# A change to a kernel

A Trainium2 kernel in Tile. Each change is traced through the code before it is run; then its result is given, and at the end why.

## The inputs

The reference program's inputs, by name, type and shape:

~~~text
x: float32 [6250, 256]
src: int32 [100000]
dst: int32 [100000]
edge_attr_32: float32 [100000, 32]
L0_gnn_gamma: float32 [256]
L0_gnn_beta: float32 [256]
L0_gnn_W_l: float32 [256, 256]
L0_gnn_b_l: float32 [256]
L0_gnn_W_r: float32 [256, 256]
L1_gnn_Wq: float32 [256, 256]
L1_gnn_bq: float32 [256]
L1_gnn_Wk: float32 [256, 256]
L1_gnn_bk: float32 [256]
L1_gnn_Wv: float32 [256, 256]
L1_gnn_bv: float32 [256]
L1_gnn_Wo: float32 [256, 256]
L1_gnn_bo: float32 [256]
L2_gnn_W0: float32 [256, 256]
L2_gnn_a_src0: float32 [4, 64]
L2_gnn_a_dst0: float32 [4, 64]
L2_gnn_b0: float32 [256]
L2_gnn_W1: float32 [256, 256]
L2_gnn_a_src1: float32 [4, 64]
L2_gnn_a_dst1: float32 [4, 64]
L2_gnn_b1: float32 [256]
L3_gnn_W_l: float32 [256, 256]
L3_gnn_b_l: float32 [256]
L3_gnn_W_r: float32 [256, 256]
L3_gnn_W_ln: float32 [256, 256]
~~~

## The kernel

This version passes the check below.

~~~python
from contextlib import ExitStack
import concourse.bass as bass
import concourse.tile as tile
from concourse import mybir
from concourse._compat import with_exitstack
F32 = mybir.dt.float32
I32 = mybir.dt.int32
AF = mybir.ActivationFunctionType
ALU = mybir.AluOpType
AX = mybir.AxisListType
ENG = mybir.EngineType
P = 128
EPS = 1e-5
LOW = -3.0e38
def broadcast_rows(v, n):
    return bass.AP(tensor=v.tensor, offset=v.offset, ap=[[0, P], [1, n]])
@with_exitstack
def gnn_stack_kernel(ctx: ExitStack, tc: tile.TileContext, ins, out):
    nc = tc.nc
    x_in = ins["x"]
    N, D = x_in.shape
    (E,) = ins["src"].shape
    assert D == 2 * P
    NB = -(-N // P)
    LAST = N - (NB - 1) * P
    EP = max(p for p in range(1, P + 1) if E % p == 0)
    EC = E // EP
    NCH = (E + NB * (P - 1)) // P
    DK = D // P
    const = ctx.enter_context(tc.tile_pool(name="const", bufs=1))
    dram = ctx.enter_context(tc.tile_pool(name="dram", bufs=1, space=bass.MemoryType.DRAM))
    diff = const.tile([P, P], F32, name="diff")
    nc.gpsimd.iota(diff, pattern=[[1, P]], base=0, channel_multiplier=-1, allow_small_or_imprecise_dtypes=True)
    iota = const.tile([P, P], F32, name="iota")
    nc.gpsimd.iota(iota, pattern=[[1, P]], base=0, channel_multiplier=0, allow_small_or_imprecise_dtypes=True)
    ident = const.tile([P, P], F32, name="ident")
    nc.vector.tensor_scalar(ident, diff, 0.0, None, op0=ALU.is_equal)
    ones = const.tile([P, P], F32, name="ones")
    nc.vector.memset(ones, 1.0)
    low = const.tile([P, 1], F32, name="low")
    nc.vector.memset(low, LOW)
    zero_row = const.tile([1, 2 * D], F32, name="zero_row")
    nc.vector.memset(zero_row, 0.0)
    x_sb = const.tile([P, NB, D], F32, name="x_sb")
    nc.vector.memset(x_sb[:, NB - 1, :], 0.0)
    nc.sync.dma_start(out=x_sb[:, : NB - 1, :], in_=x_in[: (NB - 1) * P, :].rearrange("(b p) d -> p b d", p=P))
    nc.sync.dma_start(out=x_sb[:LAST, NB - 1, :], in_=x_in[(NB - 1) * P :, :])
    stats = const.tile([P, NB, 2], F32, name="stats")
    rstd = const.tile([P, NB, 1], F32, name="rstd")
    rdeg = const.tile([P, NB, 1], F32, name="rdeg")
    def take_stats(pool, b):
        bn = pool.tile([P, nc.vector.BN_STATS_DIM], F32, name="bn")
        nc.vector.bn_stats(bn, x_sb[:, b, :])
        nc.vector.bn_aggr(stats[:, b, :], bn)
    def finish_stats(pool):
        v = pool.tile([P, NB, 1], F32, name="ln_v")
        t = pool.tile([P, NB, 1], F32, name="ln_t")
        nc.vector.tensor_scalar(v, stats[:, :, 1:2], EPS, None, op0=ALU.add)
        nc.scalar.activation(t, v, AF.Sqrt)
        nc.vector.reciprocal(rstd, t)
        nc.vector.tensor_mul(t, rstd, rstd)
        nc.vector.tensor_mul(t, t, v)
        nc.vector.tensor_scalar(t, t, -0.5, 1.5, op0=ALU.mult, op1=ALU.add)
        nc.vector.tensor_mul(rstd, rstd, t)
    def normalise(o, b):
        nc.vector.tensor_scalar(
            o, x_sb[:, b, :], stats[:, b, 0:1], rstd[:, b, :], op0=ALU.subtract, op1=ALU.mult
        )
    def load_weight(pool, w, name):
        t = pool.tile([P, DK, D], F32, name=name)
        nc.sync.dma_start(out=t, in_=w.rearrange("(k p) n -> p k n", p=P))
        return t
    def load_row(pool, v, name):
        t = pool.tile([P, D], F32, name=name)
        if len(v.shape) == 2:
            v = v.rearrange("h c -> (h c)")
        nc.sync.dma_start(out=t, in_=broadcast_rows(v, D))
        return t
    def transposed(work, psum, a, name="aT"):
        pt = psum.tile([P, DK, P], F32, name="pt")
        for k in range(DK):
            nc.tensor.transpose(pt[:, k, :], a[:, k * P : (k + 1) * P], ident)
        aT = work.tile([P, DK, P], F32, name=name)
        nc.scalar.copy(aT, pt)
        return aT
    def product(ps, pairs):
        n = len(pairs) * DK
        i = 0
        for aT, w in pairs:
            for k in range(DK):
                nc.tensor.matmul(ps, aT[:, k, :], w[:, k, :], start=(i == 0), stop=(i == n - 1))
                i += 1
    def sort_edges(key, other, name):
        table = dram.tile([P * NCH, 2], I32, name=f"edges_{name}")
        blocks = dram.tile([1, NCH], I32, name=f"blocks_{name}")
        with tc.tile_pool(name=f"sort_{name}", bufs=1) as pool, tc.tile_pool(
            name=f"sortw_{name}", bufs=2
        ) as work, tc.tile_pool(name=f"sortp_{name}", bufs=1, space=bass.MemoryType.PSUM) as psum:
            pad = pool.tile([P, NCH, 2], I32, name="pad")
            nc.gpsimd.memset(pad[:, :, 0:1], NB * P)
            nc.gpsimd.memset(pad[:, :, 1:2].bitcast(F32), -1.0)
            nc.sync.dma_start(out=table.rearrange("(p c) t -> p (c t)", p=P), in_=pad.rearrange("p c t -> p (c t)"))
            k_i = pool.tile([EP, EC], I32, name="k_i")
            o_i = pool.tile([EP, EC], I32, name="o_i")
            nc.sync.dma_start(out=k_i, in_=key.rearrange("(p c) -> p c", p=EP))
            nc.sync.dma_start(out=o_i, in_=other.rearrange("(p c) -> p c", p=EP))
            t_i = pool.tile([EP, EC], I32, name="t_i")
            blk = pool.tile([EP, EC], F32, name="blk")
            entry = pool.tile([EP, EC, 2], I32, name="entry")
            nc.vector.tensor_single_scalar(t_i, k_i, 7, op=ALU.arith_shift_right)
            nc.vector.tensor_copy(blk, t_i)
            nc.vector.tensor_single_scalar(t_i, k_i, P - 1, op=ALU.bitwise_and)
            nc.vector.tensor_copy(entry[:, :, 1].bitcast(F32), t_i)
            nc.vector.tensor_copy(entry[:, :, 0], o_i)
            cnt = pool.tile([EP, NB], F32, name="cnt")
            for b in range(NB):
                hot = work.tile([EP, EC], F32, name="hot")
                nc.vector.tensor_scalar(
                    hot, blk, float(b), None, op0=ALU.is_equal, op1=ALU.add, accum_out=cnt[:, b : b + 1]
                )
            before = pool.tile([P, P], F32, name="before")
            nc.vector.tensor_scalar(before, diff, 0.0, None, op0=ALU.is_gt)
            upto = pool.tile([P, P], F32, name="upto")
            nc.vector.tensor_scalar(upto, diff, 0.0, None, op0=ALU.is_ge)
            p_off = psum.tile([EP, NB], F32, name="p_off")
            nc.tensor.matmul(p_off, before[:EP, :EP], cnt, start=True, stop=True)
            p_tot = psum.tile([P, NB], F32, name="p_tot")
            nc.tensor.matmul(p_tot, ones[:EP, :], cnt, start=True, stop=True)
            p_col = psum.tile([NB, 1], F32, name="p_col")
            nc.tensor.matmul(p_col, cnt, ones[:EP, 0:1], start=True, stop=True)
            def chunks_of(total, shape, tag):
                i = pool.tile(shape, I32, name=f"{tag}_i")
                f = pool.tile(shape, F32, name=f"{tag}_f")
                nc.vector.tensor_scalar(i, total, float(P - 1), None, op0=ALU.add)
                nc.vector.tensor_single_scalar(i, i, 7, op=ALU.arith_shift_right)
                nc.vector.tensor_copy(f, i)
                return f
            row = chunks_of(p_tot, [P, NB], "row")
            upto_row = pool.tile([P, NB], F32, name="upto_row")
            zeros = pool.tile([P, NB], F32, name="zeros")
            nc.vector.memset(zeros, 0.0)
            nc.vector.tensor_tensor_scan(upto_row, row, zeros, 0.0, ALU.add, ALU.add)
            first = pool.tile([P, NB], F32, name="first")
            nc.vector.tensor_sub(first, upto_row, row)
            nc.vector.tensor_scalar(first, first, float(P), -1.0, op0=ALU.mult, op1=ALU.add)
            nc.vector.tensor_add(first[:EP, :], first[:EP, :], p_off)
            col = chunks_of(p_col, [NB, 1], "col")
            p_end = psum.tile([NB, 1], F32, name="p_end")
            nc.tensor.matmul(p_end, upto[:NB, :NB], col, start=True, stop=True)
            end = pool.tile([NB, 1], F32, name="end")
            nc.vector.tensor_copy(end, p_end)
            chunk_id = pool.tile([NB, NCH], F32, name="chunk_id")
            nc.gpsimd.iota(
                chunk_id, pattern=[[1, NCH]], base=0, channel_multiplier=0, allow_small_or_imprecise_dtypes=True
            )
            nc.vector.tensor_scalar(chunk_id, chunk_id, end, None, op0=ALU.is_ge)
            blocks_sb = pool.tile([1, NCH], I32, name="blocks_sb")
            for c0 in range(0, NCH, 512):
                c1 = min(NCH, c0 + 512)
                p_blk = psum.tile([1, 512], F32, name="p_blk")
                nc.tensor.matmul(p_blk[:, : c1 - c0], ones[:NB, 0:1], chunk_id[:, c0:c1], start=True, stop=True)
                nc.vector.tensor_scalar(
                    blocks_sb[:, c0:c1], p_blk[:, : c1 - c0], float(NB - 1), None, op0=ALU.min
                )
            nc.sync.dma_start(out=blocks, in_=blocks_sb)
            place = pool.tile([EP, EC], F32, name="place")
            nc.vector.memset(place, 0.0)
            zrow = pool.tile([EP, EC], F32, name="zrow")
            nc.vector.memset(zrow, 0.0)
            for b in range(NB):
                hot_i = work.tile([EP, EC], I32, name="hot_i")
                nc.vector.tensor_scalar(hot_i, blk, float(b), None, op0=ALU.is_equal)
                run = work.tile([EP, EC], F32, name="run")
                nc.vector.tensor_tensor_scan(run, hot_i, zrow, first[:EP, b : b + 1], ALU.add, ALU.add)
                nc.vector.copy_predicated(place, hot_i, run)
            place_i = pool.tile([EP, EC], I32, name="place_i")
            nc.vector.tensor_copy(place_i, place)
            at = pool.tile([EP, EC], I32, name="at")
            nc.vector.tensor_single_scalar(t_i, place_i, P - 1, op=ALU.bitwise_and)
            nc.vector.tensor_single_scalar(place_i, place_i, 7, op=ALU.arith_shift_right)
            nc.vector.scalar_tensor_tensor(at, t_i, float(NCH), place_i, op0=ALU.mult, op1=ALU.add)
            for c in range(EC):
                s = nc.gpsimd.indirect_dma_start(
                    out=table[:, :],
                    out_offset=bass.IndirectOffsetOnAxis(ap=at[:, c : c + 1], axis=0),
                    in_=entry[:, c, :],
                    in_offset=None,
                )
                tc.declare_no_dep(s.ins, group=f"scatter_{name}", reason="each edge has a row of its own")
                tc.add_to_no_dep_group(f"scatter_{name}", s.ins)
        return table, blocks
    def node_table(width, name):
        table = dram.tile([NB * P + 1, width], F32, name=name)
        nc.sync.dma_start(out=table[NB * P :, :], in_=zero_row[:, :width])
        return table
    def load_edges(pool, edges):
        table, blocks = edges
        entry = pool.tile([P, NCH, 2], I32, name="entry")
        nc.sync.dma_start(out=entry.rearrange("p c t -> p (c t)"), in_=table.rearrange("(p c) t -> p (c t)", p=P))
        blk = pool.tile([1, NCH], I32, name="blk")
        nc.sync.dma_start(out=blk, in_=blocks)
        return entry, blk
    def block_of(blk, c, engines):
        return nc.values_load(
            blk[0:1, c : c + 1],
            engines=engines,
            min_val=0,
            max_val=NB - 1,
            skip_runtime_bounds_check_because="a count of blocks, clamped to the last one on the chip",
        )
    def gather(pool, table, entry, c, width):
        g = pool.tile([P, width], F32, name="g")
        nc.gpsimd.indirect_dma_start(
            out=g[:, :],
            out_offset=None,
            in_=table[:, :],
            in_offset=bass.IndirectOffsetOnAxis(ap=entry[:, c, 0:1], axis=0),
        )
        return g
    def one_hot(pool, entry, c):
        st = pool.tile([P, P], F32, name="st")
        nc.vector.tensor_scalar(st, iota, entry[:, c, 1:2].bitcast(F32), None, op0=ALU.is_equal)
        return st
    def mean_pass(name, entry, blk, table, acc, degree):
        W = D + 1 if degree else D
        with tc.tile_pool(name=f"{name}_g", bufs=8) as gp, tc.tile_pool(name=f"{name}_w", bufs=4) as wp, tc.tile_pool(
            name=f"{name}_p", bufs=4, space=bass.MemoryType.PSUM
        ) as psum:
            for c in range(NCH):
                g = gather(gp, table, entry, c, D)
                st = one_hot(wp, entry, c)
                ps = psum.tile([P, W], F32, name="ps")
                nc.tensor.matmul(ps[:, :D], st, g, start=True, stop=True)
                if degree:
                    nc.tensor.matmul(ps[:, D:], st, ones[:, 0:1], start=True, stop=True)
                b = block_of(blk, c, (ENG.DVE,))
                a = acc[:, bass.ds(b, 1), :].rearrange("p a d -> p (a d)")
                nc.vector.tensor_add(a, a, ps)
    def attention_pass(name, entry, blk, table, acc, top, H, width, score, per_node, value):
        C = D // H
        Q = per_node.shape[-1]
        deep = 2 if H * P * 4 > nc.PSUM_BANK_SIZE_BYTES else 3
        with tc.tile_pool(name=f"{name}_g", bufs=8) as gp, tc.tile_pool(name=f"{name}_w", bufs=2) as wp, tc.tile_pool(
            name=f"{name}_s", bufs=5
        ) as sp, tc.tile_pool(name=f"{name}_p", bufs=deep, space=bass.MemoryType.PSUM) as psum, tc.tile_pool(
            name=f"{name}_pm", bufs=2, space=bass.MemoryType.PSUM
        ) as psum_m:
            live = {}
            def fetch(c):
                g = gather(gp, table, entry, c, width)
                st = one_hot(sp, entry, c)
                bank = psum.tile([P, 512], F32, name="bank")
                nc.tensor.transpose(bank[:, :P], st, ident)
                s_ne = sp.tile([P, P], F32, name="s_ne")
                nc.scalar.copy(s_ne, bank[:, :P])
                off = wp.tile([P, P], F32, name="off")
                nc.scalar.activation(off, st, AF.Identity, bias=low, scale=-LOW)
                b = block_of(blk, c, (ENG.DVE, ENG.PE))
                live[c] = dict(g=g, st=st, s_ne=s_ne, off=off, b=b, p_q=bank[:, P : P + Q])
            def scores(c):
                v = live[c]
                nc.tensor.matmul(
                    v["p_q"], v["s_ne"], per_node[:, bass.ds(v["b"], 1), :].rearrange("p a q -> p (a q)"),
                    start=True, stop=True,
                )
                v["s"] = score(sp, v["g"], v["p_q"])
            def maxima(c):
                v = live[c]
                masked = wp.tile([P, H, P], F32, name="masked")
                p_m = psum_m.tile([P, H, P], F32, name="p_m")
                for h in range(H):
                    nc.scalar.activation(masked[:, h, :], v["off"], AF.Identity, bias=v["s"][:, h : h + 1])
                    nc.tensor.transpose(p_m[:, h, :], masked[:, h, :], ident)
                m = sp.tile([P, H], F32, name="m")
                nc.vector.tensor_reduce(m, p_m, AX.X, ALU.max)
                t = top[:, bass.ds(v["b"], 1), :].rearrange("p a h -> p (a h)")
                nc.vector.tensor_max(m, m, t)
                fade = sp.tile([P, H], F32, name="fade")
                nc.vector.tensor_sub(fade, t, m)
                nc.vector.tensor_copy(t, m)
                nc.scalar.activation(fade, fade, AF.Exp)
                v["m"], v["fade"] = m, fade
            def weights(c):
                v = live[c]
                bank = psum.tile([P, 512], F32, name="bank_o")
                p_t = bank[:, D + H : D + 2 * H]
                nc.tensor.matmul(p_t, v["s_ne"], v["m"], start=True, stop=True)
                d = sp.tile([P, H, 1], F32, name="d")
                nc.vector.tensor_sub(d.rearrange("p h o -> p (h o)"), v["s"], p_t)
                msg = wp.tile([P, H, C + 1], F32, name="msg")
                nc.scalar.activation(msg[:, :, C:], d, AF.Exp)
                v["msg"], v["p_o"] = msg, bank[:, : D + H]
            def sums(c):
                v = live.pop(c)
                msg = v["msg"]
                nc.vector.tensor_mul(msg[:, :, :C], value(v["g"]), msg[:, :, C:].to_broadcast([P, H, C]))
                nc.tensor.matmul(v["p_o"], v["st"], msg.rearrange("p h c -> p (h c)"), start=True, stop=True)
                a = acc[:, bass.ds(v["b"], 1), :, :].rearrange("p a h c -> p (a h) c")
                old = wp.tile([P, H, C + 1], F32, name="old")
                nc.vector.tensor_mul(old, a, v["fade"][:, :, None].to_broadcast([P, H, C + 1]))
                nc.vector.tensor_add(a, old, v["p_o"].rearrange("p (h c) -> p h c", h=H))
            steps = [fetch, scores, maxima, weights, sums]
            for c in range(NCH + len(steps) - 1):
                for i, step in enumerate(steps):
                    if 0 <= c - i < NCH:
                        step(c - i)
    by_dst = sort_edges(ins["dst"], ins["src"], "dst")
    h_table = node_table(D, "h_table")
    with tc.tile_pool(name="l0", bufs=1) as pool, tc.tile_pool(name="l0w", bufs=3) as work, tc.tile_pool(
        name="l0p", bufs=2, space=bass.MemoryType.PSUM
    ) as psum:
        gamma = load_row(pool, ins["L0_gnn_gamma"], "gamma")
        beta = load_row(pool, ins["L0_gnn_beta"], "beta")
        for b in range(NB):
            take_stats(work, b)
        finish_stats(pool)
        for b in range(NB):
            h = work.tile([P, D], F32, name="h")
            normalise(h, b)
            nc.vector.tensor_mul(h, h, gamma)
            nc.vector.tensor_add(h, h, beta)
            nc.scalar.activation(h, h, AF.Relu)
            nc.sync.dma_start(out=h_table[b * P : (b + 1) * P, :], in_=h)
        acc = pool.tile([P, NB, D + 1], F32, name="acc")
        nc.vector.memset(acc, 0.0)
        entry, blk = load_edges(pool, by_dst)
        mean_pass("l0e", entry, blk, h_table, acc, True)
        w_l = load_weight(pool, ins["L0_gnn_W_l"], "w_l")
        w_r = load_weight(pool, ins["L0_gnn_W_r"], "w_r")
        b_l = load_row(pool, ins["L0_gnn_b_l"], "b_l")
        nc.vector.tensor_scalar(rdeg, acc[:, :, D:], 1.0, None, op0=ALU.max)
        nc.vector.reciprocal(rdeg, rdeg)
        for b in range(NB):
            h = work.tile([P, D], F32, name="h")
            nc.sync.dma_start(out=h, in_=h_table[b * P : (b + 1) * P, :])
            agg = work.tile([P, D], F32, name="agg")
            nc.vector.tensor_scalar(agg, acc[:, b, :D], rdeg[:, b, :], None, op0=ALU.mult)
            aT = transposed(work, psum, agg)
            hT = transposed(work, psum, h, "hT")
            ps = psum.tile([P, D], F32, name="ps")
            product(ps, [(aT, w_l), (hT, w_r)])
            o = work.tile([P, D], F32, name="o")
            nc.vector.tensor_add(o, ps, b_l)
            nc.vector.tensor_add(x_sb[:, b, :], x_sb[:, b, :], o)
            take_stats(work, b)
        finish_stats(pool)
        for b in range(NB):
            normalise(x_sb[:, b, :], b)
    by_src = sort_edges(ins["src"], ins["dst"], "src")
    H1 = 8
    C1 = D // H1
    kv_table = node_table(2 * D, "kv_table")
    with tc.tile_pool(name="l1", bufs=1) as pool:
        q_sb = pool.tile([P, NB, D], F32, name="q_sb")
        with tc.tile_pool(name="l1a", bufs=1) as wpool, tc.tile_pool(name="l1aw", bufs=2) as work, tc.tile_pool(
            name="l1ap", bufs=2, space=bass.MemoryType.PSUM
        ) as psum:
            w = {k: load_weight(wpool, ins[f"L1_gnn_W{k}"], f"w_{k}") for k in "qkv"}
            bias = {k: load_row(wpool, ins[f"L1_gnn_b{k}"], f"b_{k}") for k in "qkv"}
            for b in range(NB):
                xT = transposed(work, psum, x_sb[:, b, :])
                kv = work.tile([P, 2, D], F32, name="kv")
                for k, o in (("q", q_sb[:, b, :]), ("k", kv[:, 0, :]), ("v", kv[:, 1, :])):
                    ps = psum.tile([P, D], F32, name=f"ps_{k}")
                    product(ps, [(xT, w[k])])
                    nc.vector.tensor_add(o, ps, bias[k])
                nc.scalar.mul(q_sb[:, b, :], q_sb[:, b, :], C1**-0.5)
                nc.sync.dma_start(out=kv_table[b * P : (b + 1) * P, :], in_=kv.rearrange("p a d -> p (a d)"))
        acc = pool.tile([P, NB, H1, C1 + 1], F32, name="acc")
        nc.vector.memset(acc, 0.0)
        top = pool.tile([P, NB, H1], F32, name="top")
        nc.vector.memset(top, LOW)
        entry, blk = load_edges(pool, by_src)
        def score1(sp, g, p_q):
            prod = sp.tile([P, H1, C1], F32, name="prod")
            nc.vector.tensor_mul(
                prod, g[:, :D].rearrange("p (h c) -> p h c", h=H1), p_q.rearrange("p (h c) -> p h c", h=H1)
            )
            s = sp.tile([P, H1], F32, name="s")
            nc.vector.tensor_reduce(s, prod, AX.X, ALU.add)
            return s
        attention_pass(
            "l1e", entry, blk, kv_table, acc, top, H1, 2 * D, score1, q_sb,
            lambda g: g[:, D:].rearrange("p (h c) -> p h c", h=H1),
        )
        with tc.tile_pool(name="l1b", bufs=1) as wpool, tc.tile_pool(name="l1bw", bufs=3) as work, tc.tile_pool(
            name="l1bp", bufs=2, space=bass.MemoryType.PSUM
        ) as psum:
            w_o = load_weight(wpool, ins["L1_gnn_Wo"], "w_o")
            b_o = load_row(wpool, ins["L1_gnn_bo"], "b_o")
            for b in range(NB):
                rden = work.tile([P, H1, 1], F32, name="rden")
                nc.vector.tensor_scalar(rden, acc[:, b, :, C1:], 1e-30, None, op0=ALU.max)
                nc.vector.reciprocal(rden, rden)
                a = work.tile([P, H1, C1], F32, name="a")
                nc.vector.tensor_mul(a, acc[:, b, :, :C1], rden.to_broadcast([P, H1, C1]))
                aT = transposed(work, psum, a.rearrange("p h c -> p (h c)"))
                ps = psum.tile([P, D], F32, name="ps")
                product(ps, [(aT, w_o)])
                o = work.tile([P, D], F32, name="o")
                nc.vector.tensor_add(o, ps, b_o)
                nc.vector.tensor_add(x_sb[:, b, :], x_sb[:, b, :], o)
                take_stats(work, b)
            finish_stats(wpool)
            for b in range(NB):
                normalise(x_sb[:, b, :], b)
    H2 = 4
    C2 = D // H2
    with tc.tile_pool(name="l2", bufs=1) as pool:
        acc = pool.tile([P, NB, H2, C2 + 1], F32, name="acc")
        top = pool.tile([P, NB, H2], F32, name="top")
        a_dst = pool.tile([P, NB, H2], F32, name="a_dst")
        a_src = pool.tile([P, NB, H2], F32, name="a_src")
        entry, blk = load_edges(pool, by_dst)
        def normalised(work, b, bias):
            rden = work.tile([P, H2, 1], F32, name="rden")
            nc.vector.reciprocal(rden, acc[:, b, :, C2:])
            g = work.tile([P, H2, C2], F32, name="gat")
            nc.vector.tensor_mul(g, acc[:, b, :, :C2], rden.to_broadcast([P, H2, C2]))
            g = g.rearrange("p h c -> p (h c)")
            nc.vector.tensor_add(g, g, bias)
            nc.scalar.activation(g, g, AF.Gelu)
            return g
        def leaky(pool_, s, name):
            r = pool_.tile(list(s.shape), F32, name=name)
            nc.vector.scalar_tensor_tensor(r, s, 0.2, s, op0=ALU.mult, op1=ALU.max)
            return r
        def score2(sp, g, p_q):
            e = sp.tile([P, H2], F32, name="e")
            nc.vector.tensor_add(e, g[:, D:], p_q)
            return leaky(sp, e, "s")
        for i in range(2):
            hs_table = node_table(D + H2, f"hs_table{i}")
            with tc.tile_pool(name=f"l2{i}a", bufs=1) as wpool, tc.tile_pool(name=f"l2{i}w", bufs=3) as work, tc.tile_pool(
                name=f"l2{i}p", bufs=2, space=bass.MemoryType.PSUM
            ) as psum:
                w = load_weight(wpool, ins[f"L2_gnn_W{i}"], "w")
                v_src = load_row(wpool, ins[f"L2_gnn_a_src{i}"], "v_src")
                v_dst = load_row(wpool, ins[f"L2_gnn_a_dst{i}"], "v_dst")
                b0 = load_row(wpool, ins["L2_gnn_b0"], "b0") if i else None
                for b in range(NB):
                    aT = transposed(work, psum, normalised(work, b, b0) if i else x_sb[:, b, :])
                    ps = psum.tile([P, D], F32, name="ps")
                    product(ps, [(aT, w)])
                    hs = work.tile([P, D + H2], F32, name="hs")
                    nc.scalar.copy(hs[:, :D], ps)
                    nc.scalar.copy(acc[:, b, :, :C2], ps.rearrange("p (h c) -> p h c", h=H2))
                    for v, o in ((v_src, a_src[:, b, :]), (v_dst, a_dst[:, b, :])):
                        t = work.tile([P, H2, C2], F32, name="t")
                        nc.vector.tensor_mul(t.rearrange("p h c -> p (h c)"), hs[:, :D], v)
                        nc.vector.tensor_reduce(o, t, AX.X, ALU.add)
                    nc.vector.tensor_copy(hs[:, D:], a_src[:, b, :])
                    nc.sync.dma_start(out=hs_table[b * P : (b + 1) * P, :], in_=hs)
                nc.vector.memset(acc[:, :, :, C2:], 1.0)
                nc.vector.tensor_add(a_src, a_src, a_dst)
                nc.vector.scalar_tensor_tensor(
                    top.rearrange("p b h -> p (b h)"), a_src.rearrange("p b h -> p (b h)"), 0.2,
                    a_src.rearrange("p b h -> p (b h)"), op0=ALU.mult, op1=ALU.max,
                )
            attention_pass(
                f"l2{i}e", entry, blk, hs_table, acc, top, H2, D + H2, score2, a_dst,
                lambda g: g[:, :D].rearrange("p (h c) -> p h c", h=H2),
            )
        with tc.tile_pool(name="l2b", bufs=1) as wpool, tc.tile_pool(name="l2bw", bufs=3) as work:
            b1 = load_row(wpool, ins["L2_gnn_b1"], "b1")
            for b in range(NB):
                g = normalised(work, b, b1)
                nc.vector.tensor_add(x_sb[:, b, :], x_sb[:, b, :], g)
                take_stats(work, b)
            finish_stats(wpool)
            for b in range(NB):
                normalise(x_sb[:, b, :], b)
    x_table = node_table(D, "x_table")
    nc.sync.dma_start(out=x_table[: NB * P, :].rearrange("(b p) d -> p b d", p=P), in_=x_sb)
    with tc.tile_pool(name="l3", bufs=1) as pool, tc.tile_pool(name="l3w", bufs=3) as work, tc.tile_pool(
        name="l3p", bufs=1, space=bass.MemoryType.PSUM
    ) as psum:
        acc = pool.tile([P, NB, D], F32, name="acc")
        nc.vector.memset(acc, 0.0)
        entry, blk = load_edges(pool, by_dst)
        mean_pass("l3e", entry, blk, x_table, acc, False)
        w_l = load_weight(pool, ins["L3_gnn_W_l"], "w_l")
        w_r = load_weight(pool, ins["L3_gnn_W_r"], "w_r")
        w_ln = load_weight(pool, ins["L3_gnn_W_ln"], "w_ln")
        b_l = load_row(pool, ins["L3_gnn_b_l"], "b_l")
        for b in range(NB):
            agg = work.tile([P, D], F32, name="agg")
            nc.vector.tensor_scalar(agg, acc[:, b, :], rdeg[:, b, :], None, op0=ALU.mult)
            aT = transposed(work, psum, agg)
            xT = transposed(work, psum, x_sb[:, b, :], "xT")
            ps = psum.tile([P, D], F32, name="ps")
            product(ps, [(aT, w_l), (xT, w_r)])
            s = work.tile([P, D], F32, name="s")
            nc.vector.tensor_add(s, ps, b_l)
            nc.scalar.activation(s, s, AF.Relu)
            sT = transposed(work, psum, s, "sT")
            ps2 = psum.tile([P, D], F32, name="ps2")
            product(ps2, [(sT, w_ln)])
            o = work.tile([P, D], F32, name="o")
            nc.vector.tensor_add(o, ps2, x_sb[:, b, :])
            nc.vector.scalar_tensor_tensor(x_sb[:, b, :], o, 0.0, x_sb[:, b, :], op0=ALU.max, op1=ALU.add)
            take_stats(work, b)
        finish_stats(pool)
        for b in range(NB):
            o = work.tile([P, D], F32, name="o")
            normalise(o, b)
            n = P if b < NB - 1 else LAST
            nc.sync.dma_start(out=out[b * P : b * P + n, :], in_=o[:n, :])
_TRANSPOSED = ("L0_gnn_W_l", "L0_gnn_W_r", "L3_gnn_W_l", "L3_gnn_W_r", "L3_gnn_W_ln")
def kernel(**inputs):
    import numpy as np
    import concourse.bacc as bacc
    from concourse.bass_utils import run_bass_kernel_spmd
    nc = bacc.Bacc("TRN2", target_bir_lowering=False, num_devices=1)
    arrays, args = {}, {}
    for name, a in inputs.items():
        if name == "edge_attr_32":
            continue
        a = np.asarray(a)
        a = np.ascontiguousarray(a.T if name in _TRANSPOSED else a)
        arrays[f"in_{name}"] = a
        args[name] = nc.dram_tensor(f"in_{name}", a.shape, mybir.dt.from_np(a.dtype), kind="ExternalInput").ap()
    out = nc.dram_tensor("out_x", inputs["x"].shape, F32, kind="ExternalOutput").ap()
    with tile.TileContext(nc) as tc:
        gnn_stack_kernel(tc, args, out)
    r = run_bass_kernel_spmd(nc, [arrays], core_ids=[0])
    return r.results[0]["out_x"]
~~~

## The check

Each version is built for the chip and then run in the instruction-level simulator with its race detector on. The run must end, and the outputs must be finite and agree with the reference within bounds. A version can fail by a data race, a semaphore race, a deadlock, NaN or inf, wrong values, a read of memory that it has not written, or a refusal by the build. The simulator fills memory that was never written with NaN and refuses most reads of bytes that still belong to an earlier tile. Tile gives a tile its slot at its first write; tiles of one tag take their slots in the order in which the code first writes them, while other ready work may be reordered; a deadlock over slots is found when the kernel is built.

## Change 1, to the kernel above

~~~diff
--- before.py
+++ after.py
@@ -10,6 +10,7 @@
 AX = mybir.AxisListType
 ENG = mybir.EngineType
 P = 128
+GROUP = 4
 EPS = 1e-5
 LOW = -3.0e38
 def broadcast_rows(v, n):
@@ -200,14 +201,15 @@
         blk = pool.tile([1, NCH], I32, name="blk")
         nc.sync.dma_start(out=blk, in_=blocks)
         return entry, blk
-    def block_of(blk, c, engines):
-        return nc.values_load(
-            blk[0:1, c : c + 1],
+    def blocks_of(blk, c, engines):
+        _, got = nc.values_load_multi_w_load_instructions(
+            blk[0:1, c : min(c + GROUP, NCH)],
             engines=engines,
             min_val=0,
             max_val=NB - 1,
             skip_runtime_bounds_check_because="a count of blocks, clamped to the last one on the chip",
         )
+        return got
     def gather(pool, table, entry, c, width):
         g = pool.tile([P, width], F32, name="g")
         nc.gpsimd.indirect_dma_start(
@@ -223,7 +225,7 @@
         return st
     def mean_pass(name, entry, blk, table, acc, degree):
         W = D + 1 if degree else D
-        with tc.tile_pool(name=f"{name}_g", bufs=8) as gp, tc.tile_pool(name=f"{name}_w", bufs=4) as wp, tc.tile_pool(
+        with ExitStack() as ctx2, tc.tile_pool(name=f"{name}_g", bufs=8) as gp, tc.tile_pool(name=f"{name}_w", bufs=4) as wp, tc.tile_pool(
             name=f"{name}_p", bufs=4, space=bass.MemoryType.PSUM
         ) as psum:
             for c in range(NCH):
@@ -233,14 +235,16 @@
                 nc.tensor.matmul(ps[:, :D], st, g, start=True, stop=True)
                 if degree:
                     nc.tensor.matmul(ps[:, D:], st, ones[:, 0:1], start=True, stop=True)
-                b = block_of(blk, c, (ENG.DVE,))
+                if c % GROUP == 0:
+                    at = blocks_of(blk, c, (ENG.DVE,))
+                b = at[c % GROUP]
                 a = acc[:, bass.ds(b, 1), :].rearrange("p a d -> p (a d)")
                 nc.vector.tensor_add(a, a, ps)
     def attention_pass(name, entry, blk, table, acc, top, H, width, score, per_node, value):
         C = D // H
         Q = per_node.shape[-1]
         deep = 2 if H * P * 4 > nc.PSUM_BANK_SIZE_BYTES else 3
-        with tc.tile_pool(name=f"{name}_g", bufs=8) as gp, tc.tile_pool(name=f"{name}_w", bufs=2) as wp, tc.tile_pool(
+        with ExitStack() as ctx2, tc.tile_pool(name=f"{name}_g", bufs=8) as gp, tc.tile_pool(name=f"{name}_w", bufs=2) as wp, tc.tile_pool(
             name=f"{name}_s", bufs=5
         ) as sp, tc.tile_pool(name=f"{name}_p", bufs=deep, space=bass.MemoryType.PSUM) as psum, tc.tile_pool(
             name=f"{name}_pm", bufs=2, space=bass.MemoryType.PSUM
@@ -255,7 +259,9 @@
                 nc.scalar.copy(s_ne, bank[:, :P])
                 off = wp.tile([P, P], F32, name="off")
                 nc.scalar.activation(off, st, AF.Identity, bias=low, scale=-LOW)
-                b = block_of(blk, c, (ENG.DVE, ENG.PE))
+                if c % GROUP == 0:
+                    live["at"] = blocks_of(blk, c, (ENG.DVE, ENG.PE))
+                b = live["at"][c % GROUP]
                 live[c] = dict(g=g, st=st, s_ne=s_ne, off=off, b=b, p_q=bank[:, P : P + Q])
             def scores(c):
                 v = live[c]
@@ -290,20 +296,23 @@
                 msg = wp.tile([P, H, C + 1], F32, name="msg")
                 nc.scalar.activation(msg[:, :, C:], d, AF.Exp)
                 v["msg"], v["p_o"] = msg, bank[:, : D + H]
-            def sums(c):
-                v = live.pop(c)
+            def products(c):
+                v = live[c]
                 msg = v["msg"]
                 nc.vector.tensor_mul(msg[:, :, :C], value(v["g"]), msg[:, :, C:].to_broadcast([P, H, C]))
                 nc.tensor.matmul(v["p_o"], v["st"], msg.rearrange("p h c -> p (h c)"), start=True, stop=True)
+            def sums(c):
+                v = live.pop(c)
                 a = acc[:, bass.ds(v["b"], 1), :, :].rearrange("p a h c -> p (a h) c")
                 old = wp.tile([P, H, C + 1], F32, name="old")
                 nc.vector.tensor_mul(old, a, v["fade"][:, :, None].to_broadcast([P, H, C + 1]))
                 nc.vector.tensor_add(a, old, v["p_o"].rearrange("p (h c) -> p h c", h=H))
-            steps = [fetch, scores, maxima, weights, sums]
-            for c in range(NCH + len(steps) - 1):
-                for i, step in enumerate(steps):
-                    if 0 <= c - i < NCH:
-                        step(c - i)
+            steps = ((fetch, 0), (scores, 1), (maxima, 2), (weights, 3), (products, 3), (sums, 4))
+            ctx2.enter_context(tc.manual_schedule())
+            for c in range(NCH + 4):
+                for step, lag in steps:
+                    if 0 <= c - lag < NCH:
+                        step(c - lag)
     by_dst = sort_edges(ins["dst"], ins["src"], "dst")
     h_table = node_table(D, "h_table")
     with tc.tile_pool(name="l0", bufs=1) as pool, tc.tile_pool(name="l0w", bufs=3) as work, tc.tile_pool(
~~~

### Trace

1. The hunks in the diff's order.
   - `GROUP = 4`: a new constant.
   - `block_of` becomes `blocks_of`, which loads `blk[0:1, c : min(c + GROUP, NCH)]` in one call and returns a list of values.
   - `mean_pass`: `ExitStack() as ctx2` is added, and `at` is loaded when `c % GROUP == 0` and indexed by `c % GROUP`.
   - `attention_pass` opening: `ctx2` is entered before the pools.
   - `fetch`: `live["at"]` is loaded once per four chunks for DVE and PE.
   - `sums` is split into `products` (the multiply and the PE matmul into `p_o`) and `sums` (`old`, then the add into `acc`).
   - Driver: lags 0, 1, 2, 3, 3, 4, and `tc.manual_schedule()` entered before the loop. Tags touched in `attention_pass`: `g`; `off`, `masked`, `msg`, `old` in `wp`; `st`, `s_ne`, `s`, `m`, `fade`, `d`, and `prod` or `e` of the score function, in `sp`; `bank`, `bank_o`, `p_m` in PSUM.

2. Indices of the grouped load. At c = 0 the slice is 0:4; chunks 0 to 3 use entries 0 to 3. At c = 4 it is 4:8. If NCH = 4k + 2, the last load at 4k covers 4k:4k+2, and only entries 0 and 1 are asked for. No index runs off the list. The bytes come from `nc.sync.dma_start(out=blk, in_=blocks)`, which fills all NCH columns. The values were clamped by `float(NB - 1), None, op0=ALU.min`, so 0 to NB-1 holds for every entry.

3. Can a later group replace a value still needed? At trip 4, `fetch(4)` puts a new list in `live["at"]`, while `maxima(2)` and `sums(0)` still use older values. Each chunk's record stores its own `b=b`, taken from the old list, so the Python side is right. How the helper allocates registers is not printed; about eight values overlap on DVE. No printed line shows a clash. The string key `"at"` cannot collide with integer keys, and `live.pop(c)` never removes it.

4. The `mean_pass` loop. `ctx2` is empty there and does nothing. `at` is assigned at c = 0 before `at[0]` is read. The local name is separate from the `at` tile of `sort_edges`. This pass still has the ordinary scheduler. It closes.

5. Data flow of the split. In trip 3, `weights(0)` sets `v["msg"]` and `v["p_o"]`, then `products(0)` reads both; tuple order puts weights first. In trip 4, `sums(0)` pops the record after `products(0)` used it in trip 3. The last trips: for the final chunk L = NCH-1, products runs at trip L+3 and sums at L+4 = NCH+3, the last value of `range(NCH + 4)`. All chunks finish.
   The running maximum and the sum keep chunk order: `maxima` updates `top` in order, and `sums` applies each chunk's `fade` in order. The values are unaltered.

6. PSUM space. H = 8: `p_m` is 8·128·4 = 4096 B, two banks, times 2 slots = 4; `bank` and `bank_o` with deep = 2 take 4; the total is 8. H = 4: `p_m` takes 2, the other two take 6; the total is 8. The diff alters none of it.
   In `bank_o`, `p_t` at D+H and `p_o` at 0 share a bank. `weights` opens and closes its matmul group, and `products` then uses `start=True`. A start clears written-bits, not data, and the two columns ranges are disjoint, as the Trainium skill's PSUM page states. No accumulation is broken.

7. What does `manual_schedule` do to slots? Its body is not printed. The name, and the driver rewritten with explicit lags beside it, indicate that the code's order becomes the order on each engine. Without it, other ready work may overtake an instruction that waits for a slot. The slots are therefore counted with the code's order as the engine order.

8. Slots that close under that order.
   - `bank`: written in trip c, last read (`p_q`) by `scores(c)` in trip c+1. `fetch(c+2)` comes in trip c+2, so 2 slots suffice.
   - `bank_o`: written in trip c+3, read by `sums(c)` in c+4; the third tile comes in c+5. Two suffice.
   - `st` and `s_ne`: written in c, last read in c+3; five slots cover trips c to c+4.
   - `s`: c+1 to c+3. `m`: c+2 to c+3. `fade`: c+2 to c+4. Five each.
   - `masked`: lives within one trip. `msg`: written and consumed in trip c+3. `old`: within one trip. Two each.
   - `g`: written in c, last read in c+3; eight slots.

9. Another tag is `off`, in `wp` with `bufs=2`. The writer is `nc.scalar.activation(off, st, AF.Identity, bias=low, scale=-LOW)` in `fetch(c)`, lag 0. The readers are `nc.scalar.activation(masked[:, h, :], v["off"], ...)` in `maxima(c)`, lag 2.
   - Trip 0: `off(0)` takes slot 0.
   - Trip 1: `off(1)` takes slot 1.
   - Trip 2: the tuple begins with `fetch(2)`, whose `off(2)` needs slot 0. Slot 0 is free only after all eight `masked` activations of `maxima(0)`. Those come later in the same trip, after `scores(1)`.

   Does another engine free slot 0? No: both the writer and the readers are on ScalarE. With the code's order kept on ScalarE, as step 7 takes it, nothing behind the waiting activation can start. `off(2)` waits for `maxima(0)`, and `maxima(0)` stands behind `off(2)`. The cycle is closed.

10. Does the former version have the same count? Its loop also called `fetch` before `maxima` in a trip, with the same two `off` slots. There the scheduler could hold `off(2)` back and run `maxima(0)` first. The difference is only the freedom to reorder, which `manual_schedule` removes. The slot count was left at 2, while the written order needs three live tiles.

11. Does the cycle need a particular shape? It needs three chunks. NCH = (E + NB·127)//128, and a stack with several blocks and many edges has more than that. Every head count meets it, first in the `l1e` pass with H1 = 8.

12. Exit order: `ctx2` leaves after the pools, so the pools close while the mode still holds. What that means is not printed, and no fault is drawn from it.

13. Weighing. The grouped load, the split and the PSUM banks hold. The `off` tag needs three slots in the written order and has two, on one in-order engine, on every schedule that keeps that order. The one reservation is that the body of `manual_schedule` is unseen. The forecast is a deadlock over the `off` slots, found when the kernel is built, at the third fetch of the first attention pass.

Verdict before the run: it deadlocks (chance of passing: 12 in 100).

### Result

The version deadlocked.

~~~text
DeadlockException: Deadlock detected!
Tile off_18750 (needed by I-18751, InstActivation from kernel.py::261) is waiting for a slot of tag 'off' (without tag= or offset=, a tile's tag is its name) of pool 'l1e_w' (bufs=2); all of that tag's slots are held by off_18711, off_18733.
Tile g_19054 (needed by I-19057, InstDMACopy from kernel.py::215) is waiting for a slot of tag 'g' (without tag= or offset=, a tile's tag is its name) of pool 'l1e_g' (bufs=8); all of that tag's slots are held by g_18701, g_18723, g_18740, g_18782, g_18832, g_18895, g_18948, g_19001.
If the tiles on a line above must be live at the same time, raise bufs= for their tag or give some of them another tag.
  line 533, in kernel: with tile.TileContext(nc) as tc:
~~~

## Trying a fix

Step 9 found it: `off_18750`, the third `off` of `l1e_w`, waits while `off_18711` and `off_18733` hold both slots. The `g_19054` line follows, since no `products` frees a `g`. Three live tiles are needed; `sp` has five slots and costs less space than a larger `wp`.

~~~diff
--- before.py
+++ after.py
@@ -258,5 +258,5 @@
                 s_ne = sp.tile([P, P], F32, name="s_ne")
                 nc.scalar.copy(s_ne, bank[:, :P])
-                off = wp.tile([P, P], F32, name="off")
+                off = sp.tile([P, P], F32, name="off")
                 nc.scalar.activation(off, st, AF.Identity, bias=low, scale=-LOW)
                 if c % GROUP == 0:
~~~

With five slots, `off(c)` reuses the slot of `off(c-5)`, whose last reader ran in trip c-3, so ScalarE never waits for an activation behind it. The `g` slots then free in time, since each is needed for four trips. The new cost is 3 × 512 = 1536 bytes per partition of SBUF. Register use by the grouped load and the close of the manual schedule remain untested; both weigh little. Chance of passing: 86 in 100.

The patched version passed the check.

The run confirms that five `sp` slots for `off` end the deadlock, and with it the wait for `g`; the patched version was not run on a chip. The patch cures the fault and keeps the grouped load, the split and the written order, at 1536 bytes per partition. The register use and the close of the manual schedule passed too, though no run tested either hunk alone. Placing `maxima` ahead of `fetch` in the tuple would also close it, untried.

## Why change 1 failed

Under a fixed order on each engine, a write that waits for a slot also holds back everything written behind it on its engine. A tag therefore needs enough slots that no write waits for a read that stands behind it there, or for a read on another engine that depends on that write or on work standing behind it. The rule comes from the code's order and the message. Before the change the same loop order and the same two slots stood, and the ordinary scheduler could put the ready `masked` activations first.

On a chip. The build stops while the instructions are being ordered, so no program exists and nothing reaches a chip.

The trace in hindsight. The forecast was right, and steps 8, 9 and 10 decided it; their counts hold.

Steps 7, 9 and 10 rested on the unprinted body of `manual_schedule`; the result is as they inferred. The message's full `g` fits the stall rather than a shortage of its own: it is live from trip c to c+3 and has eight slots.

The pass of the patched version, which keeps the grouped loads and the split, settles for this check step 3's doubt about registers, and step 12's about `ctx2` leaving after the pools.

To carry over. When a change fixes the instruction order of a software-pipelined loop, recount each tag's `bufs` against the written order: a tile written at lag 0 and last read at lag 2 on the same engine, with its writer's step placed ahead of its reader's in the trip, needs three slots even if two sufficed under a free scheduler. Where the reads are on another engine and need, through that engine's own fixed order too, neither the waiting write nor anything written behind it, too few slots make the writer wait but close no cycle.
